# A change to a kernel

A Trainium2 kernel in raw Bass for eight cores. Each change is traced through the code before it is run; then its result is given, and at the end why.

## The inputs

From the reference program:

~~~python
kernel_name = 'mk_vit_tower_d2_tok_img256_r4_9b9c5b'
~~~

The reference program's inputs, by name, type and shape, before any split over the cores:

~~~text
x: float32 [64, 64, 64, 1]
L0_tok_p_w: float32 [32, 3]
L0_tok_p_b: float32 [32]
L0_tok_fw: float32 [4, 2, 32, 32, 12, 12, 2]
L0_tok_w1_w: float32 [4, 32, 32]
L0_tok_w1_b: float32 [4, 32]
L0_tok_w2_w: float32 [4, 32, 32]
L0_tok_w2_b: float32 [4, 32]
L0_tok_q1_w: float32 [4, 32]
L0_tok_q1_b: float32 [4]
L0_tok_q2_w: float32 [1, 4]
L0_tok_q2_b: float32 [1]
L0_attn_W_Q: float32 [64, 64]
L0_attn_W_K: float32 [64, 64]
L0_attn_W_V: float32 [64, 64]
L0_ffn_gate_w: float32 [64, 8]
L0_ffn_gate_b: float32 [8]
L0_ffn_W1: float32 [8, 64, 128]
L0_ffn_b1: float32 [8, 128]
L0_ffn_W2: float32 [8, 128, 64]
L0_ffn_b2: float32 [8, 64]
L1_attn_Wq: float32 [64, 64]
L1_attn_Wk: float32 [64, 64]
L1_attn_Wv: float32 [64, 64]
L1_attn_Wo: float32 [64, 64]
L1_ffn_router_w: float32 [8, 64]
L1_ffn_w1: float32 [8, 64, 64]
L1_ffn_b1: float32 [8, 64]
L1_ffn_w2: float32 [8, 64, 64]
L1_ffn_b2: float32 [8, 64]
~~~

## The kernel

This version passes the check below. Parts that the changes do not touch are left out, as marked.

~~~python
import concourse.bass as bass
from concourse import mybir
from contextlib import ExitStack
import numpy as np
CORES = 8
B, S, C, L, M, MID = 64 // CORES, 64, 32, 4, 12, 4
BH, BQ = 2, 4
KX, KY = 2 * M, M
K4, KXI = 4, 6
KX3, KXP = 3, 2
KYG, J4 = 3, 4
OG, O4, Y32 = 8, 4, 32
OP, O2, KYP = 16, 2, 16
COLS = B * S
# ... lines 15 to 20 stand in the diff
GT = TILES * 128
STREAMS = 2
ST = TILES // STREAMS
SC = ST * 128
WARM_START, WARM_FIRST, WARM_SECOND, WARM_FILL = 6, 1, 3, 1
WARM_SHORT, WARM_NORM, WARM_ADD, WARM_EXPERTS = 2, 8, 16, 1
# ... lines 27 to 35 left out
H_SCALE = R_SCALE * Q_SCALE
FIRST = {"xT": (S, COLS), "first_y": (S, 2 * KY)}
# ... lines 38 to 47 stand in the diff
W64_N = sum(W64.values())
TOKEN = {"rope_cos": (128, D), "rope_sin": (128, D), "mask0": (128, 128), "mask1": (128, 128), "wv1_l": (64, 128), "wo1": (64, D),
         "gate_b": (128, E), "b1_0": (128, E), "b1_1": (128, E // 2)}
SPLIT = {"w64": (64, W64_N), "w2_0": (128, 512), "w2_1": (128, 512), "b2": (1, 2 * E * D)}
PACKS = {"first": FIRST, "fwd": FWD, "lift": LIFT, "rows": ROWS, "rest": REST, "half": HALF, "token": TOKEN, "split": SPLIT}
# ... lines 53 to 57 left out
def dft_constants():
    n = np.arange(S)
    kx = np.concatenate([np.arange(M), np.arange(S - M, S)])
    ky = np.arange(KY)
    rt = np.sqrt(S)
    wx = 2 * np.pi * np.outer(kx, n) / S
    wy = 2 * np.pi * np.outer(ky, n) / S
# ... lines 65 to 99 stand in the diff
    gl = np.ones((3, 2, MID, Y32))
    gl[1] = line.reshape(2, 1, Y32)
    gr = np.ones((3, S))
# ... lines 103 to 108 left out
    out = {n: np.ascontiguousarray(a, dtype=np.float32) for n, a in out.items()}
    for name, a in (("inv_x", inv_x), ("fwd_x", X_SCALE * fwd_x), ("inv_y", U_SCALE * inv_y.reshape(128, 256)), ("fwd_y", F_SCALE * fwd_y.reshape(128, 48))):
# ... lines 111 to 118 stand in the diff
    n = np.arange(S)
    inv_freq = (1.0 / np.float32(THETA) ** (np.arange(0, D, 2, dtype=np.float32) / np.float32(D))).astype(np.float32)
    ang = (n.astype(np.float32)[:, None] * inv_freq[None, :]).astype(np.float64)
    cos = np.repeat(np.cos(ang).T, 2, axis=0)
    sin = np.repeat(np.sin(ang).T, 2, axis=0)
# ... lines 124 to 132 left out
def allocate(nc, ctx, d):
    f32, f16 = mybir.dt.float32, mybir.dt.float16
    sb = lambda n, s, t=f32: ctx.enter_context(nc.sbuf_tensor(n, s, t))
# ... lines 136 to 145 left out
    t.modes = [sb(f"mode_weights{i}", [128, KYG, J4, KXI, 64]) for i in range(2)]
    t.s_bd = sb("s_block_diagonal", [128, KYG, J4, 64, KXI])
    t.s_acc = sb("s_spectrum", [KSLAB, KYG, J4, K4, C])
    t.d = sb("d_spectrum", [128, KYG, SLAB])
# ... lines 150 to 156 stand in the diff
    t.gs = [sb(f"gs_{i}", [128, BQ, 2, KY, C], f16) for i in "hl"]
    t.q = [sb(f"q_{i}", [128, 2, OP, MID, Y32], f16) for i in "hl"]
    t.q_full = sb("q_full", [128, OP, MID, Y32])
    t.acc = sb("head_acc", [128, 2, COLS])
    t.g0 = sb("image_y_spectrum", [128, BQ, 2, KY])
# ... lines 162 to 193 left out
def build_program(nc, d, out):
    f32 = mybir.dt.float32
    ALU, ACT, X_AXIS = mybir.AluOpType, mybir.ActivationFunctionType, mybir.AxisListType.X
    with ExitStack() as ctx:
# ... lines 198 to 212 stand in the diff
        ld_token, ld_split = sem("token_constants_loaded"), sem("token_weights_loaded")
        ld_modes = [[sem(f"mode_weights{i}_{g}_loaded") for g in range(KYG)] for i in range(2)]
        zeroed, bd_zeroed = sem("y_places_zeroed"), sem("block_diagonal_zeroed")
# ... lines 216 to 223 left out
        tr_ps, bd_act, bd_dve = sem("s_transposed"), sem("s_placed_by_act"), sem("s_placed_by_dve")
        mix_ps, p_act, p_dve = sem("modes_mixed"), sem("products_copied_by_act"), sem("products_copied_by_dve")
        y_ps, y_sb = [sem("products_transposed_" + k) for k in ("re", "im")], sem("y_combined")
        y_re = sem("y_real_weights")
        w1_ps, y_high, y_low = sem("w1_product"), sem("y_high"), sem("y_low")
        t_ps, t_high, t_low = sem("t_product"), sem("t_high"), sem("t_low")
        u_ps, r_high, r_low = sem("u_product"), sem("r_high"), sem("r_low")
        g_ps, g_high, g_low = sem("g_product"), sem("g_high"), sem("g_low")
        g_full, gp_high, gp_low = sem("g_copied"), sem("g_high_by_pool"), sem("g_low_by_pool")
        q_ps, q_out = sem("q_product"), sem("q_sums_copied")
        head_sum, head_relu, f_ps, tok_rdy = sem("head_sum"), sem("head_relu"), sem("head_product"), sem("tokens_ready")
        tw_split, wvo_ps, wvo_sb = sem("token_weights_split"), sem("wvo_product"), sem("wvo_split")
        ts = {n: sem("token_" + n) for n in ("bn", "var", "dev", "rstd", "x", "tr", "xh", "xl", "qk", "rope", "q", "k", "v", "vc", "sc", "att", "ctx", "h", "lg", "lgc",
                                             "gate_step", "shifted", "tanh", "hid", "high", "low", "y", "prod", "pair", "sum", "memset")}
        stored = sem("output_stored")
        GROUPS = KYG * KX3
        def products_copied(eng, l, n):
            if n % 2 == 0:
# ... lines 242 to 247 stand in the diff
            return QB if l < L - 1 else GB
        def experts_of(n):
            return (E, D, 0) if n == 0 else (E // 2, 2 * D, E)
        with nc.Block() as block:
            @block.sync
            def _(sp):
                sp.dma_start(t.pack["first"][:], d["first"]).then_inc(ld_first, 16)
# ... lines 255 to 261 left out
                sp.dma_start(t.pack["half"][:], d["half"]).then_inc(ld_half, 16)
# ... lines 263 to 267 left out
                for l in range(2, L):
                    for g in range(KYG):
                        sp.wait_ge(mix_ps, (l - 2) * GROUPS + KX3 * (g + 1))
# ... lines 271 to 274 left out
                sp.dma_start(out.rearrange("(q h) x y -> (h x) q y", h=BH), t.tok[:]).then_inc(stored, 16)
                sp.wait_ge(stored, 16)
            @block.gpsimd
            def _(pool):
                P = nc.gpsimd
                P.memset(t.s_bd[:], 0.0).then_inc(bd_zeroed, 1)
                pool.wait_ge(ld_rest, 16)
                pool.wait_ge(ar_sb, 1)
                def q_split(l):
# ... lines 284 to 287 left out
                    P.tensor_tensor(t.q_full[:], c["eye"][:, None, None, :].broadcast_to((128, OP, MID, Y32)),
                                    t.a_rep[:, :, l, :, None].broadcast_to((128, OP, MID, Y32)), ALU.mult).then_inc(q_step, 1)
# ... lines 290 to 292 left out
                    P.tensor_tensor(t.q[1][:, l % 2], t.q_full[:], t.q[0][:, l % 2], ALU.subtract).then_inc(q_rdy, 1)
                def g_split(l):
                    for n in range(GP):
# ... lines 296 to 298 left out
                        P.tensor_tensor(y_spectrum(t, 1, n), t.g_full[n % 2], y_spectrum(t, 0, n), ALU.subtract).then_inc(gp_low, 1)
                def head_share(l):
                    for h in range(2):
                        pool.wait_ge(q_out, 2 * (l - 1) + h + 1)
                        pool.wait_ge(acc_rdy, 2 * l)
                        P.tensor_tensor(t.acc[:, h], t.acc[:, h], t.q_sum[:, h], ALU.add).then_inc(acc_rdy, 1)
# ... lines 305 to 310 left out
                for h in range(2):
                    v = t.acc[:, h].rearrange("p (b x) -> p b x", x=S)
                    P.tensor_tensor(t.acc[:, h], t.acc[:, h], t.w_img[:, 0:1].broadcast_to((128, COLS)), ALU.mult).then_inc(acc_img, 1)
                    pool.wait_ge(acc_img, h + 1)
                    P.tensor_tensor(v, v, t.g2[:, None, S * h:S * h + S].broadcast_to((128, B, S)), ALU.add).then_inc(acc_rdy, 1)
# ... lines 316 to 321 left out
                count = [0]
                def step(ins):
                    count[0] += 1
                    ins.then_inc(tw_split, 1)
                    pool.wait_ge(tw_split, count[0])
# ... lines 327 to 348 left out
                def experts(n):
                    H, _, base = experts_of(n)
                    for k in range(H):
                        if k not in FULL[n]:
# ... lines 353 to 355 left out
                            P.tensor_tensor(t.hid_l[:, k % HID], t.hid[:, k % HID], t.hid_h[:, k % HID], ALU.subtract).then_inc(ts["low"], 1)
# ... lines 357 to 376 left out
                pool.wait_ge(ts["prod"], E + 3)
                P.tensor_tensor(t.prod[2][:, :, 0:D], t.prod[2][:, :, 0:D], t.prod[2][:, :, D:2 * D], ALU.add).then_inc(ts["pair"], 1)
# ... lines 379 to 387 stand in the diff
                for q in range(BQ):
                    last = mm(T0[:, 2 * KY * q:2 * KY * (q + 1)], c["xT"][:, 128 * q:128 * q + 128], c["first_y"], start=True, stop=True)
                last.then_inc(g0_ps, 1)
                keep_warm(WARM_FIRST)
# ... lines 392 to 398 left out
                def head_weights():
# ... lines 400 to 405 left out
                    mm(Q0[0:3, 256:384], c["p12"], c["q1a"], start=True, stop=True).then_inc(head_ps, 1)
                def head_spread():
                    pe.wait_ge(a_sb, 1)
                    mm(Q0[:, 256:512], c["odd_even"], t.a_mid[:], start=True, stop=True).then_inc(ar_ps, 1)
# ... lines 410 to 434 left out
                def mix(l, g):
                    pe.wait_ge(bd_act, 2 * (l * KYG + g + 1))
                    pe.wait_ge(bd_dve, 2 * (l * KYG + g + 1))
                    pe.wait_ge(ld_modes[l % 2][g], 16 * (l // 2 + 1))
                    for x3 in range(KX3):
                        if g == 1:
                            pe.wait_ge(bd_act, 2 * (l * KYG + x3 + 1))
                            pe.wait_ge(bd_dve, 2 * (l * KYG + x3 + 1))
# ... lines 443 to 449 left out
                def to_channels(l, g, k):
                    for x3 in range(KX3):
                        products_copied(pe, l, g * KX3 + x3)
                    products_copied(pe, l, KX3 + g if k == 0 else 2 * KX3 + g)
# ... lines 454 to 477 stand in the diff
                    if n == 1 and l == 0:
                        pe.wait_ge(grid_sb, 1)
                    elif n == 1 and l < L - 1:
                        pe.wait_ge(q_out, 2 * l)
                    elif n == 1:
                        pe.wait_ge(wvo_sb, 2)
                    for step, (a, b, k) in enumerate((a, b, k) for a, b in ((0, "h"), (0, "l"), (1, "h")) for k in range(2)):
                        if step == 4:
                            pe.wait_ge(t_low, l * OG // 2 + n // 2 + 1)
                        for i in range(2):
# ... lines 488 to 494 stand in the diff
                    if n >= 2:
                        pe.wait_ge(g_full, l * GP + n - 1)
                    for i in range(2):
                        pe.wait_ge(r_high, 2 * (l * OG + n) + i + 1)
                        for q in range(BQ):
                            o = GB[n % 2][:, 96 * q:96 * q + 96].rearrange("p (m o) -> p m o", o=O4)[:, :, O2 * i:O2 * i + O2]
                            for a, b in ((0, "h"), (0, "l"), (1, "h")):
                                if a == 1 and q == 0:
                                    pe.wait_ge(r_low, 2 * (l * OG + n) + i + 1)
                                last = mm(o, t.r[a][:, n, i, 128 * q:128 * q + 128], c["fwd_y_" + b], start=(a == 0 and b == "h"), stop=(a == 1))
                    last.then_inc(g_ps, 1)
                def q_product(l, n, pairs=(0, 1)):
                    first, final = n == 0 and l < L - 1, n == OG - 1 and l != L - 2
# ... lines 508 to 512 left out
                    pe.wait_ge(r_low, 2 * (l * OG + (n if l == L - 1 else OG - 1) + (0 if last_unit else 1)))
                    if last_unit:
                        pe.wait_ge(r_high, 2 * UNITS)
                    for i in pairs:
                        for step, (a, b) in enumerate(((0, 0), (0, 1), (1, 0))):
                            if last_unit and a == 1:
# ... lines 519 to 525 stand in the diff
                def d_product(l, g):
                    pe.wait_ge(g_low, l * (OG - GP))
                    pe.wait_ge(gp_low, l * GP)
# ... lines 529 to 535 left out
                for l in range(L):
# ... lines 537 to 561 left out
                    if l > 0:
                        fill(3)
# ... lines 564 to 571 stand in the diff
                    if l == 0:
                        pe.wait_ge(ld_half, 16)
# ... lines 574 to 576 left out
                    if l == L - 1:
                        pe.wait_ge(ld_token, 16)
                        mm(G0[:, 0:D], c["wv1_l"], c["wo1"], start=True, stop=True).then_inc(wvo_ps, 1)
# ... lines 580 to 608 left out
                def attention(n):
                    token_transposes(2 * n)
                    for s in range(STREAMS):
                        pe.wait_ge(ts["xl"], STREAMS * 2 * n + s + 1)
                        xs = t.xs[:, SC * s:SC * s + SC]
                        for o, name in ((UB[s], f"wqk{n}"), (GB[s], "wqks0"))[:2 - n]:
                            mm(o[:, 0:SC], w(name, 0), xs, start=True, stop=False)
                            mm(o[:, 0:SC], w(name, 1), xs, start=False, stop=True).then_inc(ts["qk"], 1)
# ... lines 617 to 631 left out
                    for s in range(STREAMS):
# ... lines 633 to 637 left out
                        last.then_inc(ts["ctx"], 1)
# ... lines 639 to 650 left out
                def experts(n):
                    H, W, base = experts_of(n)
                    def hidden(k):
                        if k >= RING:
                            pe.wait_ge(ts["high"], base + k - RING + 1)
                        mm(HID_BANKS[k % RING], w(f"w1_{n}", 0, k * 128, (k + 1) * 128), t.xs, start=True, stop=False)
                        mm(HID_BANKS[k % RING], w(f"w1_{n}", 1, k * 128, (k + 1) * 128), t.xs, start=False, stop=True).then_inc(ts["hid"], 1)
# ... lines 658 to 664 stand in the diff
                        if k >= Y_RING:
                            pe.wait_ge(ts["prod"], base + k - Y_RING + 1)
                        o = Y_BANKS[k % Y_RING][:, 0:TILES * W].rearrange("p (t w) -> p t w", t=TILES)
                        mm(o, t.ones[:], t.b2hl[:, n, None, k * W:(k + 1) * W].broadcast_to((33, TILES, W)), start=True, stop=False)
# ... lines 669 to 681 left out
                keep_warm(WARM_NORM)
                pe.wait_ge(tw_split, 13)
                pe.wait_ge(wvo_sb, 2)
                for n in range(2):
                    attention(n)
# ... lines 687 to 693 stand in the diff
                cp = ACT.Copy
                act.wait_ge(lift_zeroed, 2)
                act.dma_start(t.d[KY:3 * KY, 0], d["grid_spec"]).then_inc(ld_lift, 16)
                act.dma_start(t.pack["lift"][0:3 * KY], d["lift"]).then_inc(ld_lift, 16)
# ... lines 698 to 700 left out
                A(t.g0[:].rearrange("p q k y -> p (q k y)"), T0[:, 0:BQ * 2 * KY], cp).then_inc(g0_sb, 1)
                act.wait_ge(e_ps, 1)
                A(t.d[0:KY, 0], Q0[0:KY, 0:SLAB], cp).then_inc(e_sb, 1)
                def t_high_part(l, p):
# ... lines 705 to 708 left out
                    A(t.t1[0][:, n % 2].rearrange("p k (b x) -> p k b x", x=S), T[:].rearrange("p (b k x) -> p k b x", k=2, x=S), cp).then_inc(t_high, 1)
                for l in range(L):
                    if l > 0:
                        if l > 1:
                            act.wait_ge(acc_rdy, 2 * l)
                        for g in (0, 2):
                            act.wait_ge(d_ps, (l - 1) * KYG + g + 1)
                            A(t.d[:, g], LEFT[g][:, 0:SLAB], cp, scale=1 / (GS_SCALE * X_SCALE)).then_inc(d_sb[g], 1)
                    else:
                        act.wait_ge(bd_zeroed, 1)
# ... lines 719 to 725 stand in the diff
                    for g in range(KYG):
# ... lines 727 to 736 stand in the diff
                    t_high_part(l, 0)
# ... lines 738 to 751 stand in the diff
                            act.wait_ge(g_ps, l * OG + n)
                            g = GB[(n - 1) % 2][:, 0:BQ * 96].rearrange("p (n o) -> p n o", o=O4)
                            if n - 1 < GP:
                                if n >= 3:
                                    act.wait_ge(gp_low, l * GP + n - 2)
                                A(t.g_full[(n - 1) % 2], g, cp, scale=GS_SCALE / G_SCALE).then_inc(g_full, 1)
                            else:
                                A(y_spectrum(t, 0, n - 1), g, cp, scale=GS_SCALE / G_SCALE).then_inc(g_high, 1)
                for s in range(STREAMS):
                    for h in range(2):
                        act.wait_ge(head_sum, 2 * s + h + 1)
                        part = t.acc[:, h, SC * s:SC * s + SC]
                        A(part, part, ACT.Relu).then_inc(head_relu, 1)
                act.wait_ge(tw_split, 13)
                A(t.warm[:], t.warm[:], ACT.Gelu)
                def high_part(m):
                    for s in range(STREAMS):
                        act.wait_ge(ts["tr"], STREAMS * m + s + 1)
                        A(t.xs[0:64, SC * s:SC * s + SC], TB[s][0:64, 0:SC], cp).then_inc(ts["xh"], 1)
                def experts(n):
                    H, _, base = experts_of(n)
                    for k in range(H):
# ... lines 774 to 781 left out
                        if k == 0:
                            act.wait_ge(ts["shifted"], n + 1)
                            A(t.prob, t.prob, ACT.Tanh, scale=0.5 / POWER).then_inc(ts["tanh"], 1)
                for n in range(2):
                    high_part(2 * n)
                    if n == 1:
                        for s in range(STREAMS):
                            act.wait_ge(ts["qk"], 2 * STREAMS + s + 1)
                            A(t.q_t[:, SC * s:SC * s + SC], UB[s][0:64, 0:SC], cp).then_inc(ts["q"], 1)
                    act.wait_ge(ts["v"], n + 1)
                    A(t.v, Q0[:, 0:TILES * D], cp).then_inc(ts["vc"], 1)
# ... lines 793 to 795 left out
            def _(dve):
                V = nc.vector
                V.memset(t.zeros[:], 0.0).then_inc(warm, 1)
                V.memset(t.d[:, 0], 0.0).then_inc(lift_zeroed, 1)
# ... lines 800 to 806 stand in the diff
                    V.tensor_tensor(t.t1[1][:, n % 2].rearrange("p k (b x) -> p k b x", x=S), T[:].rearrange("p (b k x) -> p k b x", k=2, x=S),
                                    t.t1[0][:, n % 2].rearrange("p k (b x) -> p k b x", x=S), ALU.subtract).then_inc(t_low, 1)
                for l in range(L):
                    if l > 0:
# ... lines 811 to 813 left out
                        V.tensor_scalar(t.d[:, 1], LEFT[1][:, 0:SLAB], 1 / (GS_SCALE * X_SCALE), None, ALU.mult).then_inc(d_sb[1], 1)
                    for g in range(KYG):
                        dve.wait_ge(w2_ps, l * KYG + g + 1)
                        v = t.s_acc[:, g].rearrange("p j k i -> p (j k i)")
                        if l == 0:
                            V.tensor_copy(v, RIGHT[g][0:KSLAB, :]).then_inc(s_add, 1)
                        else:
                            V.tensor_tensor(v, v, RIGHT[g][0:KSLAB, :], ALU.add).then_inc(s_add, 1)
                    if l == 0:
                        dve.wait_ge(bd_zeroed, 1)
# ... lines 824 to 830 stand in the diff
                        V.tensor_scalar(t.q2c[:], c["eye"], c["q2s"], 1.0 / (H_SCALE * Q_SCALE), ALU.mult, ALU.mult).then_inc(q2_sb, 1)
                    for n in range(1, GROUPS, 2):
# ... lines 833 to 844 stand in the diff
                            V.tensor_tensor(t.gl[:], c["grid_l"].rearrange("p (h n) -> p h n", h=2), Q0[0:3, None, 256:384].broadcast_to((3, 2, 128)), ALU.mult).then_inc(head_w, 1)
# ... lines 846 to 855 stand in the diff
                        V.tensor_copy(t.g2[:], Q0[:, 128:256]).then_inc(grid_sb, 1)
                    if l == L - 1:
                        dve.wait_ge(wvo_ps, 1)
                        V.tensor_copy(t.wvo_h[:], G0[:, 0:D]).then_inc(wvo_sb, 1)
# ... lines 860 to 863 left out
                        V.tensor_tensor(t.wvo_l[0:64], G0[0:64, 0:D], t.wvo_h[0:64], ALU.subtract).then_inc(wvo_sb, 1)
                    for n in range(OG + 1):
# ... lines 866 to 872 stand in the diff
                            dve.wait_ge(g_high, l * (OG - GP) + n - GP)
                            V.scalar_tensor_tensor(y_spectrum(t, 1, n - 1), GB[(n - 1) % 2][:, 0:BQ * 96].rearrange("p (n o) -> p n o", o=O4), GS_SCALE / G_SCALE,
                                                   y_spectrum(t, 0, n - 1), ALU.mult, ALU.subtract).then_inc(g_low, 1)
                dve.wait_ge(q_ps, UNITS)
                dve.wait_ge(acc_rdy, 2 * (L - 1))
                for s in range(STREAMS):
                    for h in range(2):
                        part = t.acc[:, h, SC * s:SC * s + SC]
                        V.tensor_tensor(part, part, QB[h][:, SC * s:SC * s + SC], ALU.add).then_inc(head_sum, 1)
# ... lines 882 to 886 left out
                def layernorm(m):
                    for s in range(STREAMS):
                        part = slice(ST * s, ST * s + ST)
                        if m == 0:
                            dve.wait_ge(f_ps, s + 1)
                            V.tensor_scalar(t.tok[:, part].rearrange("p q y -> p (q y)"), UB[s][:, 0:ST * D], c["q2b"], None, ALU.add).then_inc(tok_rdy, 1)
                            dve.wait_ge(tok_rdy, s + 1)
                        elif m % 2:
                            n = m // 2
                            dve.wait_ge(ts["ctx"], STREAMS * n + s + 1)
                            V.tensor_tensor(t.tok[:, part], t.tok[:, part], GB[s][:, 0:ST * D].rearrange("p (t n) -> p t n", t=ST), ALU.add).then_inc(ts["h"], 1)
# ... lines 898 to 900 left out
                        count = 2 * TILES * m + 2 * ST * s
                        for k in range(ST * s, ST * s + ST):
                            V.bn_stats(t.stats[:, k], t.tok[:, k]).then_inc(ts["bn"], 1)
                        dve.wait_ge(ts["bn"], count + ST)
                        for k in range(ST * s, ST * s + ST):
                            V.bn_aggr(t.mv[:, k], t.stats[:, k]).then_inc(ts["bn"], 1)
                        dve.wait_ge(ts["bn"], count + 2 * ST)
                        V.tensor_scalar(t.var_eps[:, part, None], t.mv[:, part, 1:2], EPS, None, ALU.add).then_inc(ts["var"], 1)
                    for s in range(STREAMS):
                        part = slice(ST * s, ST * s + ST)
                        V.tensor_tensor(t.x[:, part], t.tok[:, part], t.mv[:, part, 0:1].broadcast_to((128, ST, D)), ALU.subtract).then_inc(ts["dev"], 1)
                        dve.wait_ge(ts["dev"], STREAMS * m + s + 1)
                        dve.wait_ge(ts["rstd"], STREAMS * m + s + 1)
                        V.tensor_tensor(t.x[:, part], t.x[:, part], t.rstd[:, part, None].broadcast_to((128, ST, D)), ALU.mult).then_inc(ts["x"], 1)
                    for s in range(STREAMS):
                        dve.wait_ge(ts["xh"], STREAMS * m + s + 1)
                        V.tensor_tensor(t.xs[64:128, SC * s:SC * s + SC], TB[s][0:64, 0:SC], t.xs[0:64, SC * s:SC * s + SC], ALU.subtract).then_inc(ts["xl"], 1)
                def attention(n):
                    layernorm(2 * n)
                    for s in range(STREAMS):
                        part = slice(SC * s, SC * s + SC)
                        if n == 0:
                            for i, (dst, b, table) in enumerate(((t.rope_a, UB, "rope_cos"), (t.rope_b, GB, "rope_sin"))):
                                dve.wait_ge(ts["qk"], 2 * s + i + 1)
                                V.tensor_tensor(dst[:, part].rearrange("p (b x) -> p b x", x=S), b[s][:, 0:SC].rearrange("p (b x) -> p b x", x=S),
                                                c[table][:, None, :].broadcast_to((128, 2 * ST, S)), ALU.mult).then_inc(ts["rope"], 1)
                            dve.wait_ge(ts["rope"], 2 * (s + 1))
                            V.tensor_tensor(t.k_t[:, part], t.rope_a[64:128, part], t.rope_b[64:128, part], ALU.add).then_inc(ts["k"], 1)
                        else:
                            dve.wait_ge(ts["qk"], 2 * STREAMS + s + 1)
                            V.tensor_copy(t.k_t[:, part], UB[s][64:128, 0:SC]).then_inc(ts["k"], 1)
# ... lines 932 to 983 left out
                def weight(n, k, tiles=slice(0, TILES)):
# ... lines 985 to 990 left out
                    V.tensor_tensor(o, y, g.broadcast_to(tuple(y.shape)), ALU.mult).then_inc(ts["prod"], 1)
# ... lines 992 to 1028 left out
                for i in range(2):
                    for s in range(STREAMS):
                        tiles = slice(ST * s, ST * s + ST)
                        dve.wait_ge(ts["sum"], SUMS + STREAMS * (i - 1) + s + 1 if i else SUMS)
                        V.tensor_tensor(t.tok[:, tiles], t.tok[:, tiles], t.prod[3][:, tiles, D * i:D * i + D], ALU.add).then_inc(ts["sum"], 1)
                for i, k in enumerate((0, 2)):
                    dve.wait_ge(ts["pair"], 6 + i)
# ... lines 1036 to 1044 stand in the diff
    return t.gs[half][:, :, :, :, O4 * n:O4 * n + O4].rearrange("p q k y o -> p (q k y) o")
def token_layout(g):
    f = lambda a: np.ascontiguousarray(a, dtype=np.float32)
# ... lines 1048 to 1066 left out
    o["b2"] = f(np.concatenate([g["L0_ffn_b2"].reshape(1, -1), g["L1_ffn_b2"].reshape(1, -1)], 1))
    return o | token_constants()
def weight_layout(inp):
    p_w, p_b, fw = inp["L0_tok_p_w"], inp["L0_tok_p_b"], inp["L0_tok_fw"]
# ... lines 1071 to 1081 stand in the diff
    o["bias_rows"] = np.concatenate([p_b.reshape(1, -1), b2[:L - 1].reshape(1, -1), b1.reshape(1, -1)], 1)
    o["bias_s"] = np.concatenate([p_b[None], b2]).T
    w = fw.transpose(0, 1, 4, 2, 5, 6, 3).reshape(L, K4, KXI, C, KY, 2, C)
    o["w_modes"] = np.ascontiguousarray(w.transpose(0, 1, 3, 4, 2, 5, 6).reshape(L * 128, KY * KXI * 64))
# ... lines 1086 to 1104 left out
def kernel(**inputs):
# ... lines 1106 to 1112 left out
    for core in range(CORES):
        own = shared | {"xT": x[core].transpose(3, 0, 1, 2).reshape(S, COLS)}
# ... lines 1115 to 1122 left out
~~~

## The check

Each version is built for the chip and then run in the instruction-level simulator with its race detector on. The run must end, and the outputs must be finite and agree with the reference within bounds. A version can fail by a data race, a semaphore race, a deadlock, NaN or inf, wrong values, a read of memory that it has not written, or a refusal by the build. The simulator fills memory that was never written with NaN and refuses most reads of bytes that still belong to an earlier tile.

## Change 1, to the kernel above

~~~diff
--- before.py
+++ after.py
@@ -15,6 +15,9 @@
 SLAB = K4 * 2 * B * KXI
 KSLAB = SLAB // K4
 ROW = O4 * KY
+J2, JP = 2, 2
+KY_ORDER = [J4 * g + J2 * p + j for p in range(JP) for g in range(KYG) for j in range(J2)]
+PAIRS = B // 2
 PADDED = 64
 LO = 64
 D, E, TILES = 64, 8, 4
@@ -38,10 +41,10 @@
 FWD = {"fwd_x_f": (128, 192), "ident": (128, 128)}
 LIFT = {"lift": (3 * KY, KYG * 128)}
 ROWS = {"dc_s": (1, KSLAB), "dc_y": (1, 128), "bias_rows": (1, 2 * L * C)}
-REST = {"w2_bd": (128, 3 * 128), "w1_bd": (128, L * 128),
+REST = {"w2_bd": (128, 3 * 128), "w1_bd": (128, L * 64),
         "q1a": (33, 128), "p0": (33, 1), "p12": (33, 3), "bias_s": (32, 5), "grid_l": (3, 256), "grid_r": (3, S),
         "w2_c": (32, L * C), "q1_t": (32, MID), "odd_even": (32, 128), "own_pair": (32, OP), "eye": (128, Y32), "q2s": (128, 1), "q2b": (128, 1)}
-HALF = {"inv_x_h": (112, 128), "inv_x_l": (112, 128), "inv_y_h": (128, 256), "inv_y_l": (128, 256),
+HALF = {"inv_x_h": (128, 128), "inv_x_l": (128, 128), "inv_y_h": (128, 256), "inv_y_l": (128, 256),
         "fwd_y_h": (128, 48), "fwd_y_l": (128, 48), "fwd_x_h": (128, 192), "fwd_x_l": (128, 192)}
 W64 = {"wqk0": 128, "wqks0": 128, "wv0": 64, "gate_w0": E, "w1_0": E * 128, "wqk1": 128, "gate_w1": E, "w1_1": E * D}
 W64_AT = {n: sum(list(W64.values())[:k]) for k, n in enumerate(W64)}
@@ -65,35 +68,35 @@
     cx, sx, cy, sy = np.cos(wx) / rt, np.sin(wx) / rt, np.cos(wy) / rt, np.sin(wy) / rt
     twice = np.where(ky == 0, 1.0, 2.0)[:, None]
     c4, s4 = cx.reshape(K4, KXI, S), sx.reshape(K4, KXI, S)
-    fwd_x = np.zeros((BH, S, 2, K4, 2, BH, KXI))
+    fwd_x = np.zeros((BH, S, 2, K4, BH, 2, KXI))
     for b in range(BH):
-        fwd_x[b, :, 0, :, 0, b], fwd_x[b, :, 1, :, 0, b] = c4.transpose(2, 0, 1), s4.transpose(2, 0, 1)
-        fwd_x[b, :, 0, :, 1, b], fwd_x[b, :, 1, :, 1, b] = -s4.transpose(2, 0, 1), c4.transpose(2, 0, 1)
+        fwd_x[b, :, 0, :, b, 0], fwd_x[b, :, 1, :, b, 0] = c4.transpose(2, 0, 1), s4.transpose(2, 0, 1)
+        fwd_x[b, :, 0, :, b, 1], fwd_x[b, :, 1, :, b, 1] = -s4.transpose(2, 0, 1), c4.transpose(2, 0, 1)
     fwd_x = fwd_x.reshape(128, 192)
     order = lambda a: a.reshape(K4, KX3, KXP, S).transpose(1, 2, 0, 3)
-    inv_x = np.zeros((KX3, KXP, K4, 2, 2, S))
-    inv_x[:, :, :, 0, 0], inv_x[:, :, :, 1, 0] = order(cx), -order(sx)
-    inv_x[:, :, :, 0, 1], inv_x[:, :, :, 1, 1] = order(sx), order(cx)
+    inv_x = np.zeros((KX3, KXP, 2, K4, 2, S))
+    inv_x[:, :, 0, :, 0], inv_x[:, :, 1, :, 0] = order(cx), -order(sx)
+    inv_x[:, :, 0, :, 1], inv_x[:, :, 1, :, 1] = order(sx), order(cx)
     inv_x = T_SCALE * inv_x.reshape(ROW, 2 * S)
     inv_y = np.zeros((OP // O4, O2, KYP, 2, 2, O2, Y32))
     fwd_y = np.zeros((2, O2, Y32, 2, KY, O2))
     for o in range(O2):
         for h in range(2):
             y = slice(h * Y32, (h + 1) * Y32)
-            inv_y[:, o, :KY, 0, h, o] = (twice * cy)[:, y]
-            inv_y[:, o, :KY, 1, h, o] = -(twice * sy)[:, y]
+            inv_y[:, o, :KY, 0, h, o] = (twice * cy)[KY_ORDER, y]
+            inv_y[:, o, :KY, 1, h, o] = -(twice * sy)[KY_ORDER, y]
             fwd_y[h, o, :, 0, :, o] = cy[:, y].T
             fwd_y[h, o, :, 1, :, o] = -sy[:, y].T
     out = {"first_y": np.concatenate([cy.T, -sy.T], 1), "fwd_x_f": fwd_x}
     line = np.linspace(0.0, 1.0, S)
-    grid = np.zeros((2, KY, K4, 2, B, KXI))
+    grid = np.zeros((2, KY, K4, B, 2, KXI))
     for g, image in enumerate((np.broadcast_to(line[:, None], (S, S)), np.broadcast_to(line[None, :], (S, S)))):
         f = (cx - 1j * sx) @ image @ (cy - 1j * sy).T
         f = f.reshape(K4, KXI, KY).transpose(2, 0, 1)
-        grid[g, :, :, 0], grid[g, :, :, 1] = f.real[:, :, None], f.imag[:, :, None]
+        grid[g, :, :, :, 0], grid[g, :, :, :, 1] = f.real[:, :, None], f.imag[:, :, None]
     out["grid_spec"] = grid.reshape(2 * KY, SLAB)
-    dc_s = np.zeros((2, B, KXI))
-    dc_s[0, :, 0] = S
+    dc_s = np.zeros((B, 2, KXI))
+    dc_s[:, 0, 0] = S
     dc_y = np.zeros((2, PADDED))
     dc_y[:, 0] = S
     out["dc_s"], out["dc_y"] = dc_s.reshape(1, -1), dc_y.reshape(1, -1)
@@ -111,8 +114,8 @@
         hi = a.astype(np.float16)
         lo = (a - hi.astype(np.float64)).astype(np.float16)
         if name == "inv_x":
-            gap, zero = np.zeros((LO - ROW, 2 * S), np.float16), np.zeros((LO, 2 * S), np.float16)
-            hi, lo = np.concatenate([hi, gap, hi]), np.concatenate([lo, zero])
+            gap = np.zeros((LO - ROW, 2 * S), np.float16)
+            hi, lo = (np.concatenate([a, gap, a, gap]) for a in (hi, lo))
         out[name + "_h"], out[name + "_l"] = hi, lo
     return out
 def token_constants():
@@ -150,7 +153,7 @@
     t.q_sum = t.d[:].rearrange("p g n -> p (g n)")[:, 0:2 * COLS].rearrange("p (h n) -> p h n", h=2)
     t.p = sb("mode_products", [128, KYG, KX3, 256])
     t.y = sb("y_spectrum", [128, KYG, B, PADDED])
-    t.ys = sb("y_split", [128, B, C, KYP], f16)
+    t.ys = [sb(f"y_split_{i}", [128, PAIRS, C, KYP], f16) for i in "hl"]
     t.zeros = sb("zeros", [128, 1], f16)
     t.t1 = [sb(f"t1_{i}", [128, 2, 2, COLS], f16) for i in "hl"]
     t.r = [sb(f"r_{i}", [128, OG, 2, COLS], f16) for i in "hl"]
@@ -198,15 +201,14 @@
         sem = lambda n: ctx.enter_context(nc.semaphore(n))
         t = allocate(nc, ctx, d)
         c = t.c
-        T = ctx.enter_context(nc.psum_tensor("bank_t", [128, 2 * COLS], f32))
-        U0, U1, G0, G1, Q0, Q1 = (ctx.enter_context(nc.psum_tensor("bank_" + n, [128, COLS], f32)) for n in ("u0", "u1", "g0", "g1", "q0", "q1"))
-        T0, T1 = T[:, 0:COLS], T[:, COLS:2 * COLS]
-        LEFT, RIGHT = (T0, T1, U0[:]), (U1[:], G0[:], G1[:])
-        W1_BANKS = (T0, U1[:], T1, G0[:])
+        T, U, G = (ctx.enter_context(nc.psum_tensor("bank_" + n, [128, 2 * COLS], f32)) for n in "tug")
+        Q0, Q1 = (ctx.enter_context(nc.psum_tensor("bank_" + n, [128, COLS], f32)) for n in ("q0", "q1"))
+        (T0, T1), (U0, U1), (G0, G1) = ((x[:, 0:COLS], x[:, COLS:2 * COLS]) for x in (T, U, G))
+        LEFT, RIGHT = (T0, T1, U0), (U1, G0, G1)
         MIX = (RIGHT, LEFT, RIGHT)
-        TB, UB, GB, QB = (T0, T1), (U0, U1), (G0, G1), (Q0, Q1)
+        TB, UB, GB, QB = (T0, T1), (U0, U1), (G0, G1), (Q0[:], Q1[:])
         FULL = ((0, 1, 4, 6, 7), (0, 1, 2, 3))
-        HID_BANKS, Y_BANKS = (T0, T1, U0[:]), (U1, G0, G1, Q1)
+        HID_BANKS, Y_BANKS = (T0, T1, U0), (U1, G0, G1, Q1)
         UNITS = L * OG
         SUMS = 5
         ld_first, ld_fwd, ld_lift, ld_rest, ld_half, ld_img = (sem(n + "_loaded") for n in ("first", "fwd", "lift", "rest", "half", "head_images"))
@@ -242,6 +244,8 @@
                 eng.wait_ge(p_act, l * 5 + n // 2 + 1)
             else:
                 eng.wait_ge(p_dve, l * 4 + n // 2 + 1)
+        def w1_out(q):
+            return (T, U, G)[q % 3][:].rearrange("p (j n) -> p j n", j=JP)[:, :, 0:C * KY // JP].rearrange("p j (o n) -> p o j n", o=C)
         def u_banks(l, n):
             if n % 2 == 0:
                 return UB
@@ -379,9 +383,9 @@
             @block.tensor
             def _(pe):
                 mm, tr = nc.tensor.matmul, nc.tensor.transpose
-                def keep_warm(count, bank=Q1):
+                def keep_warm(count, bank=Q1[:]):
                     for _ in range(count):
-                        mm(bank[:], t.zeros[:].broadcast_to((128, 128)), t.zeros[:].broadcast_to((128, COLS)), start=True, stop=True)
+                        mm(bank, t.zeros[:].broadcast_to((128, 128)), t.zeros[:].broadcast_to((128, COLS)), start=True, stop=True)
                 pe.wait_ge(warm, 1)
                 keep_warm(WARM_START)
                 pe.wait_ge(ld_first, 16)
@@ -454,24 +458,29 @@
                     for x3 in range(KX3):
                         last = tr((LEFT, RIGHT)[k][g][:, 128 * x3:128 * x3 + 128], t.p[:, g, x3, 128 * k:128 * k + 128], c["ident"])
                     last.then_inc(y_ps[k], 1)
-                def w1_mix(l, bp):
+                def w1_mix(l, q):
                     pe.wait_ge(y_sb, 2 * (l + 1) * KYG)
-                    o = W1_BANKS[bp][:, 0:C * KY].rearrange("p (o y) -> p o y", y=KY)
+                    if q == 3:
+                        pe.wait_ge(y_low, l * PAIRS + 1)
                     for g in range(KYG):
-                        last = mm(o[:, :, J4 * g:J4 * g + J4], t.y[:, g, 2 * bp:2 * bp + 2].rearrange("p b n -> p (b n)"), c["w1_bd"][:, 128 * l:128 * l + 128], start=True, stop=(g > 0))
-                        if g == 0:
-                            last = mm(o[:, :, 0], c["dc_y"], c["bias_rows"][:, C * (L + l):C * (L + l) + C], start=False, stop=True)
+                        for p in range(JP):
+                            own = slice(64 * p, 64 * p + 64)
+                            last = mm(w1_out(q)[:, :, p, J2 * g:J2 * g + J2], t.y[own, g, 2 * q:2 * q + 2].rearrange("p b n -> p (b n)"), c["w1_bd"][own, 64 * l:64 * l + 64],
+                                      start=True, stop=(g + p > 0))
+                            if g + p == 0:
+                                mm(w1_out(q)[:, :, 0, 0], c["dc_y"][0:64], c["bias_rows"][0:64, C * (L + l):C * (L + l) + C], start=False, stop=True)
                     last.then_inc(w1_ps, 1)
                 def t_product(l, p):
                     if p > 0:
                         pe.wait_ge(t_low, l * OG // 2 + p)
-                    for b in range(B):
-                        if p == 0 and b % 4 == 0:
-                            pe.wait_ge(y_low, l * B + b + 2)
-                        elif p == 0:
-                            pe.wait_ge(y_low, l * B + b + 1)
-                        for i in range(2):
-                            last = mm(T[:, 128 * b:128 * b + 128], t.ys[0:112, b, 8 * p:8 * p + 8].rearrange("p a n -> p (a n)"), c["inv_x_h" if i == 0 else "inv_x_l"], start=(i == 0), stop=(i == 1))
+                    else:
+                        pe.wait_ge(y_low, (l + 1) * PAIRS)
+                    for q in range(PAIRS):
+                        for step, (a, i) in enumerate(((0, "h"), (0, "l"), (1, "h"))):
+                            for h in range(2):
+                                half = slice(64 * h, 64 * h + 64)
+                                last = mm(TB[h][:, 128 * q:128 * q + 128], t.ys[a][half, q, 8 * p:8 * p + 8].rearrange("p a n -> p (a n)"), c["inv_x_" + i][half],
+                                          start=(step == 0), stop=(step == 2))
                     last.then_inc(t_ps, 1)
                 def u_product(l, n):
                     pe.wait_ge(t_high, l * OG // 2 + n // 2 + 1)
@@ -488,7 +497,7 @@
                             if step == 0 and n >= 2:
                                 pe.wait_ge(r_low, 2 * (l * OG + n - 2) + i + 1)
                             own = slice(32 * (2 * (n % 2) + i), 32 * (2 * (n % 2) + i) + 32)
-                            last = mm(u_banks(l, n)[i][:], c["inv_y_" + b][own, 128 * k:128 * k + 128], t.t1[a][own, n // 2 % 2, k], start=(step == 0), stop=(step == 5))
+                            last = mm(u_banks(l, n)[i], c["inv_y_" + b][own, 128 * k:128 * k + 128], t.t1[a][own, n // 2 % 2, k], start=(step == 0), stop=(step == 5))
                             if step == 5:
                                 last.then_inc(u_ps, 1)
                 def g_product(l, n):
@@ -519,7 +528,7 @@
                                 pe.wait_ge(r_low, 2 * (l * OG + n) + i + 1)
                             for h in range(2):
                                 half = slice(64 * h, 64 * h + 64)
-                                last = mm(QB[h][:], t.q[b][half, l % 2, 2 * n + i].rearrange("p m y -> p (m y)"), t.r[a][half, n, i],
+                                last = mm(QB[h], t.q[b][half, l % 2, 2 * n + i].rearrange("p m y -> p (m y)"), t.r[a][half, n, i],
                                           start=(first and i == 0 and step == 0), stop=(final and i == 1 and step == 2))
                     if 1 in pairs:
                         last.then_inc(q_ps, 1)
@@ -564,8 +573,8 @@
                     if l == 0:
                         head_weights()
                         keep_warm(WARM_SECOND)
-                    for bp in range(B // 2):
-                        w1_mix(l, bp)
+                    for q in range(PAIRS):
+                        w1_mix(l, q)
                     if l == 0:
                         head_spread()
                     fill(2)
@@ -658,7 +667,7 @@
                     for k in range(RING):
                         hidden(k)
                     pe.wait_ge(ts["lgc"], n + 1)
-                    keep_warm(WARM_EXPERTS, Q0)
+                    keep_warm(WARM_EXPERTS, Q0[:])
                     for k in range(H):
                         if k + RING < H:
                             hidden(k + RING)
@@ -687,7 +696,7 @@
                     gate(n)
                     experts(n)
                     if n == 0:
-                        keep_warm(WARM_ADD, Q0)
+                        keep_warm(WARM_ADD, Q0[:])
             @block.scalar
             def _(act):
                 A = nc.scalar.activation
@@ -719,7 +728,7 @@
                     for g in range(KYG):
                         act.wait_ge(tr_ps, l * KYG + g + 1)
                         for k in (0, 1):
-                            A(placed(t, g, k), LEFT[g][C * k:C * k + C, 0:J4 * KSLAB].rearrange("p (j n) -> p j n", j=J4), cp).then_inc(bd_act, 1)
+                            A(placed(t, g, k), LEFT[g][C * k:C * k + C, 0:J4 * KSLAB].rearrange("p (j n x) -> p j n x", j=J4, x=KXI), cp).then_inc(bd_act, 1)
                     for n in range(0, GROUPS, 2):
                         act.wait_ge(mix_ps, l * GROUPS + n + 1)
                         A(t.p[:, n // KX3, n % KX3], MIX[n // KX3][n % KX3][:, 0:256], cp).then_inc(p_act, 1)
@@ -727,10 +736,10 @@
                         act.wait_ge(y_ps[0], l * KYG + g + 1)
                         if l == 0:
                             act.wait_ge(zeroed, 1)
-                        A(t.y[:, g, :, 0:ROW].rearrange("p b (x c) -> p x c b", c=2), LEFT[g][:, 0:B * ROW].rearrange("p (x c b) -> p x c b", c=2, b=B), cp).then_inc(y_re, 1)
-                    for b in range(B):
-                        act.wait_ge(w1_ps, l * B // 2 + b // 2 + 1)
-                        A(t.ys[0:ROW, b, :, 0:KY], W1_BANKS[b // 2][64 * (b % 2):64 * (b % 2) + ROW, 0:C * KY].rearrange("p (a n) -> p a n", n=KY), cp).then_inc(y_high, 1)
+                        A(t.y[:, g, :, 0:ROW].rearrange("p b (x n) -> p x b n", n=2 * K4), LEFT[g][:, 0:B * ROW].rearrange("p (x b n) -> p x b n", b=B, n=2 * K4), cp).then_inc(y_re, 1)
+                    for q in range(PAIRS):
+                        act.wait_ge(w1_ps, l * PAIRS + q + 1)
+                        A(y_split(t, 0, q), w1_out(q), cp).then_inc(y_high, 1)
                     if l == 0:
                         act.wait_ge(ar_ps, 1)
                         A(t.a_rep[:].rearrange("p o l m -> p (o l m)"), Q0[:, 256:512], cp).then_inc(ar_sb, 1)
@@ -738,14 +747,14 @@
                     if 0 < l < L - 1:
                         act.wait_ge(q_ps, l * OG)
                         for h in range(2):
-                            A(t.q_sum[:, h], QB[h][:], cp).then_inc(q_out, 1)
+                            A(t.q_sum[:, h], QB[h], cp).then_inc(q_out, 1)
                     for n in range(OG + 1):
                         if n < OG:
                             for h in range(2):
                                 act.wait_ge(u_ps, 2 * (l * OG + n) + h + 1)
                                 if l > 0 and h == 0:
                                     act.wait_ge(q_ps, (l - 1) * OG + n + 1)
-                                A(t.r[0][:, n, h], u_banks(l, n)[h][:], ACT.Relu).then_inc(r_high, 1)
+                                A(t.r[0][:, n, h], u_banks(l, n)[h], ACT.Relu).then_inc(r_high, 1)
                         if n % 2 == 0 and n // 2 + 1 < OG // 2:
                             t_high_part(l, n // 2 + 1)
                         if n >= 1 and l < L - 1:
@@ -800,7 +809,8 @@
                 V.memset(t.pack["lift"][:], 0.0).then_inc(lift_zeroed, 1)
                 V.memset(t.pack["rows"][:], 0.0).then_inc(rows_zeroed, 1)
                 V.memset(t.y[:], 0.0)
-                V.memset(t.ys[:][:], 0.0).then_inc(zeroed, 1)
+                V.memset(t.ys[0][:], 0.0)
+                V.memset(t.ys[1][:], 0.0).then_inc(zeroed, 1)
                 def t_low_part(l, p):
                     n = l * OG // 2 + p
                     dve.wait_ge(t_high, n + 1)
@@ -824,7 +834,7 @@
                     for g in range(KYG):
                         dve.wait_ge(tr_ps, l * KYG + g + 1)
                         for k in (2, 3):
-                            V.tensor_copy(placed(t, g, k), LEFT[g][C * k:C * k + C, 0:J4 * KSLAB].rearrange("p (j n) -> p j n", j=J4)).then_inc(bd_dve, 1)
+                            V.tensor_copy(placed(t, g, k), LEFT[g][C * k:C * k + C, 0:J4 * KSLAB].rearrange("p (j n x) -> p j n x", j=J4, x=KXI)).then_inc(bd_dve, 1)
                     if l == 0:
                         dve.wait_ge(ld_rest, 16)
                         V.tensor_reduce(c["p12"][0:32, 2:3], c["bias_s"], X_AXIS, ALU.add).then_inc(bias_sum, 1)
@@ -833,12 +843,12 @@
                         dve.wait_ge(mix_ps, l * GROUPS + n + 1)
                         V.tensor_copy(t.p[:, n // KX3, n % KX3], MIX[n // KX3][n % KX3][:, 0:256]).then_inc(p_dve, 1)
                     for g in range(KYG):
-                        y = t.y[:, g, :, 0:ROW].rearrange("p b (x c) -> p x b c", c=2)
-                        im = RIGHT[g][:, 0:B * ROW].rearrange("p (x c b) -> p x c b", c=2, b=B)
+                        y = t.y[:, g, :, 0:ROW].rearrange("p b (x c k) -> p x b c k", c=2, k=K4)
+                        im = RIGHT[g][:, 0:B * ROW].rearrange("p (x b c k) -> p x b c k", b=B, c=2, k=K4)
                         dve.wait_ge(y_ps[1], l * KYG + g + 1)
                         dve.wait_ge(y_re, l * KYG + g + 1)
                         for k, sign in ((0, ALU.subtract), (1, ALU.add)):
-                            V.tensor_tensor(y[:, :, :, k], y[:, :, :, k], im[:, :, 1 - k], sign).then_inc(y_sb, 1)
+                            V.tensor_tensor(y[:, :, :, k], y[:, :, :, k], im[:, :, :, 1 - k], sign).then_inc(y_sb, 1)
                         if l == 0 and g == KYG - 1:
                             dve.wait_ge(head_ps, 1)
                             V.tensor_scalar(t.w_img[:], Q0[:, 0:1], H_SCALE, None, ALU.mult).then_inc(head_w, 1)
@@ -846,10 +856,9 @@
                             dve.wait_ge(a_ps, 1)
                             V.tensor_tensor(t.a_mid[:].rearrange("p (u n) -> p u n", u=OP), Q0[0:C, None, 384:384 + L * MID].broadcast_to((C, OP, L * MID)),
                                             c["own_pair"][:, :, None].broadcast_to((C, OP, L * MID)), ALU.mult).then_inc(a_sb, 1)
-                    for b in range(B):
-                        dve.wait_ge(y_high, l * B + b + 1)
-                        V.tensor_tensor(t.ys[LO:LO + ROW, b, :, 0:KY], W1_BANKS[b // 2][64 * (b % 2):64 * (b % 2) + ROW, 0:C * KY].rearrange("p (a n) -> p a n", n=KY),
-                                        t.ys[0:ROW, b, :, 0:KY], ALU.subtract).then_inc(y_low, 1)
+                    for q in range(PAIRS):
+                        dve.wait_ge(y_high, l * PAIRS + q + 1)
+                        V.tensor_tensor(y_split(t, 1, q), w1_out(q), y_split(t, 0, q), ALU.subtract).then_inc(y_low, 1)
                     t_low_part(l, 0)
                     if l == 0:
                         dve.wait_ge(grid_ps, 1)
@@ -866,7 +875,7 @@
                         if n < OG:
                             for h in range(2):
                                 dve.wait_ge(r_high, 2 * (l * OG + n) + h + 1)
-                                V.scalar_tensor_tensor(t.r[1][:, n, h], u_banks(l, n)[h][:], 0.0, t.r[0][:, n, h], ALU.max, ALU.subtract).then_inc(r_low, 1)
+                                V.scalar_tensor_tensor(t.r[1][:, n, h], u_banks(l, n)[h], 0.0, t.r[0][:, n, h], ALU.max, ALU.subtract).then_inc(r_low, 1)
                         if n % 2 == 0 and n // 2 + 1 < OG // 2:
                             t_low_part(l, n // 2 + 1)
                         if n - 1 >= GP and l < L - 1:
@@ -1036,9 +1045,12 @@
                     dve.wait_ge(ts["sum"], SUMS + 2 * STREAMS + i)
                     V.tensor_tensor(t.tok[:], t.tok[:], t.prod[k][:, :, 0:D], ALU.add).then_inc(ts["sum"], 1)
 def slab(bank, q):
-    return bank[:, 0:SLAB].rearrange("p (a n) -> p a n", n=B * KXI)[:, :, BH * KXI * q:BH * KXI * (q + 1)]
+    first = 4 * (q % 2) + q // 2
+    return bank[:, 0:SLAB].rearrange("p (k b n) -> p k b n", k=K4, b=B)[:, :, first:first + 3:2]
 def placed(t, g, k):
-    return t.s_bd[C * k:C * k + C, g, :, 16 * k:16 * k + 16].rearrange("p j n x -> p j (n x)")
+    return t.s_bd[C * k:C * k + C, g].rearrange("p j (n k) x -> p j n k x", k=K4)[:, :, :, k]
+def y_split(t, half, q):
+    return t.ys[half][:, q, :, 0:KY].rearrange("p o (j n) -> p o j n", j=JP)
 def weighted(t, n, k):
     return t.prod[k % HID][:, :, D * (k // HID):D * (k // HID) + D] if n == 0 else t.prod[k]
 def y_spectrum(t, half, n):
@@ -1071,11 +1083,11 @@
     w1, b1, w2, b2 = inp["L0_tok_w1_w"], inp["L0_tok_w1_b"], inp["L0_tok_w2_w"], inp["L0_tok_w2_b"]
     q1, q1b, q2, q2b = inp["L0_tok_q1_w"], inp["L0_tok_q1_b"], inp["L0_tok_q2_w"], inp["L0_tok_q2_b"]
     o = dft_constants() | token_layout(inp)
-    w2_bd, w1_bd = np.zeros((J4, C, L - 1, J4, C), np.float32), np.zeros((J4, C, L, C, J4), np.float32)
+    w2_bd, w1_bd = np.zeros((J4, C, L - 1, J4, C), np.float32), np.zeros((J4, C, L, C, J2), np.float32)
     lift = np.zeros((3, KYG, J4, KYG, J4, C), np.float32)
     for j in range(J4):
         w2_bd[j, :, :, j] = w2[:L - 1].transpose(2, 0, 1)
-        w1_bd[j, :, :, :, j] = w1.transpose(2, 0, 1)
+        w1_bd[j, :, :, :, j % J2] = w1.transpose(2, 0, 1)
         for g in range(KYG):
             lift[:, g, j, g, j] = p_w.T
     o["w2_bd"], o["w1_bd"], o["lift"] = w2_bd.reshape(128, -1), w1_bd.reshape(128, -1), lift.reshape(3 * KY, KYG * 128)
~~~

### Trace

1. The hunks, in order:
- Constants `J2, JP`, `KY_ORDER` and `PAIRS` = 4 appear.
- `REST["w1_bd"]` goes from L·128 to L·64 columns; `inv_x_*` grows from 112 to 128 rows.
- `fwd_x`, `grid` and `dc_s` put the batch slot before re/im; `inv_x` puts re/im before K4; `inv_y` rows follow `KY_ORDER`.
- The inverse-x halves become [a, gap, a, gap].
- `t.ys` becomes two tiles [128, 4, 32, 16].
- PSUM becomes three two-bank tensors T, U, G plus Q0 and Q1; bank names become views.
- `w1_out` and `y_split` are new; `w1_mix`, `t_product`, `keep_warm`, `placed`, `slab`, the ACT and DVE copies, and the counts on `y_high`, `y_low` change.
- The host's `w1_bd` uses `j % J2`.

2. PSUM space. T, U and G are [128, 1024] fp32, 4 KiB each, which is two banks; Q0 and Q1 are one each. 3·2+2 = 8 banks, exactly PSUM. `T0 = x[:, 0:COLS]` is 512 fp32, one bank. The views are sliced as the tensors were (`RIGHT[g][0:KSLAB, :]`, `QB[h][:, ...]`). `keep_warm` now passes `bank` bare: the default is `Q1[:]`, and both printed callers with a bank pass `Q0[:]`. Calls in left-out lines cannot be checked.

3. Spectrum column order. SLAB = 4·2·8·6 = 384. `fwd_x` columns per y part are (K4, BH, 2, KXI) = 96. `slab` gives [p, 4, 2, 12], steps 96, 24, 1, also 96 elements in the same order. Question: does the slice run out? For q=3, first = 4·1+1 = 5, slice 5:8:2 gives 5 and 7; b has 8 entries, so it fits. q=0 gives 0,2; q=1 gives 4,6; q=2 gives 1,3. Every slot is taken once.

4. Does the slot order come back to the true batch? `t_product` takes pair q, half h, so slot 2q+h, and writes `TB[h][:, 128*q:...]`, position 4h+q in T. `t_high_part` reads T as "(b k x)", so position is the COLS batch. Batch 2q' lies at slot 2·(2q' mod 4) + (2q')//4 = 4·(q' mod 2) + q'//2, which is `first`; batch 2q'+1 lies at first+2. Example: batch 5 has position 5 = h 1, q 1, slot 3; `slab` q'=2 gives slots 1 and 3. The permutation is undone.

5. Through the mix. `dc_s` as (B, 2, KXI) and `grid` as (K4, B, 2, KXI) match d's columns. The 96 rows of `s_acc` are now (b, ri, x). The copy reads "p (j n x)" with n=16, giving [32, 4, 16, 6]; `placed` splits 64 as (n k) and picks k, also [32, 4, 16, 6]. Column = (2b+ri)·4+k. Are off-diagonal places still zero? Partition block k writes only columns with that k, and `P.memset(t.s_bd[:], 0.0)` zeroes all of it first. The lines forming the mix's stationary operand are left out; s_bd's shape is unchanged.

6. After the product transposes, columns are (x 6, b 8, c 2, k 4). ACT's "p (x b n)" with n=8 fills y rows x·8+4c+k. DVE's `y[:, :, :, k]` and `im[:, :, :, 1 - k]` are both [128, 6, 8, 4], one PSUM input and one SBUF input, and combine re − im[1], then im + im[0]. `inv_x` rows (KX3, KXP, 2, K4) give the same 48-row order. Rows 48..63 of y stay zero from `V.memset(t.y[:], 0.0)`.

7. `w1_mix` shapes. `w1_out` is [128, 32, 2, 6], steps 6, 512, 1. For p, g the output is [128, 32, 2]; the moving operand `w1_bd[own, 64*l:64*l+64]` has (o, j2) = 64 columns; the stationary operand is 64 partitions × 128 columns. Partitions 0..63 are j=0,1 and 64..127 are j=2,3, as `j % J2` is filled. Stored index is 6p+2g+j, which is `KY_ORDER`: entry 6 is p=1, g=0, j=0, ky 2. `inv_y` uses `[KY_ORDER, y]`, while `fwd_y`, on the way out, stays natural. The bias goes to index 0, ky 0.

8. Do two row tiles meet in one bank? The Trainium skill's PSUM page warns that TensorE writes from different row tiles into one bank collide. p=0 writes T0/U0/G0 and p=1 writes T1/U1/G1. The bias is cut to `c["dc_y"][0:64]`, the row tile of p=0, and goes to the p=0 bank. In `t_product` half h writes `TB[h]`. No bank is shared between the halves.

9. Written bits. A `start=True` clears the whole bank. In p=0's bank the order is g=0 product, bias (`start=False`, bits just set, adds), then g=1, g=2 on other columns with nothing left to accumulate. p=1's bank only overwrites. In `t_product` all three steps of pair q end in each bank before pair q+1 starts. `dc_y` needs 64 partitions; `V.memset(t.pack["rows"][:], 0.0)` zeroes the whole pack, though its partition count is in left-out lines.

10. Reuse of banks. q = 0,1,2,3 writes T, U, G, T. Before q=0, `pe.wait_ge(y_sb, 2 * (l + 1) * KYG)` closes the reads of LEFT (DVE waited `y_re`) and RIGHT. Before q=3, `y_low` ≥ 4l+1: DVE's subtraction of q=0 is complete, and it waited `y_high` ≥ 4l+1, so ACT's read is complete. `t_product` p=0 waits 4(l+1), so T's second contents are read as well, and later writes of U and G behind it are covered. Layer 3: q=3 waits 13, the end waits 16; totals agree. ACT and DVE never share a bank here: DVE reads pair q only after ACT's copy, while ACT moves to another tensor.

11. Can the new wait in q=3 deadlock? At l=0 DVE, before its y_low loop, waits `head_ps` and `a_ps`. `head_ps` comes from `head_weights()`, issued before `w1_mix`. The producer of `a_ps` is in left-out lines; `head_spread`, after the loop, waits on `a_sb` and so is not shown to be that producer. ACT's `ar_ps` wait stands after its pair loop. No cycle shows in printed lines.

12. `ys` contents. Both tiles are memset, the second with `zeroed`; DVE's queue is strict FIFO, and ACT waits `zeroed` at l=0. Columns 12..15 stay zero; rows 48..63 receive zero products against zero gap rows. Size is 2·4096 = 8192 B, as before. Terms hi·h, hi·l, lo·h remain, so the accuracy is that of the split before. ACT and DVE read two banks in one operand; the Trainium skill's errata page allows reading several PSUM banks in one instruction.

13. Weighing: no fault survives. The riskiest access is `w1_out(3)` rewriting T while pairs are still being read, closed by `pe.wait_ge(y_low, l * PAIRS + 1)`; what remains open is the left-out `a_ps` producer, and bank arguments, the mix's stationary operand and the partition count of the rows pack in left-out lines. The forecast is that the version passes.

Verdict before the run: it passes the check (chance of passing: 86 in 100).

### Result

The version passed the check.

## Why change 1 passed

A near version failed with a data race:

~~~text
PsumBankConflict: PSUM bank conflict (core 0): Activation READ(bank_u) and the earlier PE WRITE(bank_u) both use PSUM bank 2, partitions 0-31, and nothing orders them: the earlier instruction is PE instruction #163 and engine Activation is only synchronized with PE instructions through #157.
Prior Instruction I-500 :  PE Matmult out=[dt.float32@bank_u_set+196:[[1024, 128], [6, 32], [1, 2]]] in=[dt.float32@pack_rest_set+384:[[1407, 64], [1, 64]], dt.float32@y_spectrum_set+1152:[[1536, 64], [1, 128]]] start_tensor_calc=True stop_tensor_calc=True tile_size=(64, 128) tile_position=(0, 0) 
[cut]
~~~

From that version to this one:

~~~diff
--- before.py
+++ after.py
@@ -246,5 +246,5 @@
                 eng.wait_ge(p_dve, l * 4 + n // 2 + 1)
         def w1_out(q):
-            return (U, G)[q // 2][:].rearrange("p (j n) -> p j n", j=JP)[:, :, C * KY // JP * (q % 2):C * KY // JP * (q % 2 + 1)].rearrange("p j (o n) -> p o j n", o=C)
+            return (T, U, G)[q % 3][:].rearrange("p (j n) -> p j n", j=JP)[:, :, 0:C * KY // JP].rearrange("p j (o n) -> p o j n", o=C)
         def u_banks(l, n):
             if n % 2 == 0:
@@ -461,4 +461,6 @@
                 def w1_mix(l, q):
                     pe.wait_ge(y_sb, 2 * (l + 1) * KYG)
+                    if q == 3:
+                        pe.wait_ge(y_low, l * PAIRS + 1)
                     for g in range(KYG):
                         for p in range(JP):
@@ -472,10 +474,8 @@
                     if p > 0:
                         pe.wait_ge(t_low, l * OG // 2 + p)
+                    else:
+                        pe.wait_ge(y_low, (l + 1) * PAIRS)
                     for q in range(PAIRS):
                         for step, (a, i) in enumerate(((0, "h"), (0, "l"), (1, "h"))):
-                            if p == 0 and step == 0:
-                                pe.wait_ge(y_high, l * PAIRS + q + 1)
-                            elif p == 0 and a == 1:
-                                pe.wait_ge(y_low, l * PAIRS + q + 1)
                             for h in range(2):
                                 half = slice(64 * h, 64 * h + 64)
~~~

The easiest place to break is the bank that one pair's reader shares with the next pair's writer. `w1_out` gives pairs 0, 1 and 2 a tensor each, T, U and G, through `(T, U, G)[q % 3]`. Only pair 3 returns to T, behind `pe.wait_ge(y_low, l * PAIRS + 1)`. DVE's subtraction of pair 0 follows ACT's copy through `y_high`, so that one wait covers both reads. `t_product` then overwrites T behind `pe.wait_ge(y_low, (l + 1) * PAIRS)`.

The near version used `(U, G)[q // 2]`, with pairs 0 and 1 in different columns of U. The message's write at offset 196 is 192 + 4, and its y operand at 1152 is 1024 + 128: pair 1, g = 2, p = 0. That is the sixth of seven matmuls, so #163 puts pair 0's last at #157, exactly where ACT is synchronized. The reader is thus ACT's copy of pair 0, since its copy of pair 1 waits on `w1_ps` until all of pair 1 is written; it meets pair 1 in bank 2, U's first bank.

The deciding rule is in the message and the Trainium skill's PSUM page: two engines unordered on one bank and quadrant conflict, whatever columns they touch. The skill page reports this as a collision on trn2; neither version is shown run on a chip.

The trace in hindsight. The forecast was right. Step 10 decided it: it walked T, U, G, T, gave pair 3 the count 4l + 1, and noted that ACT moves to another tensor while DVE still reads; the near version loses that property. The clash that the message names is the matching one on PE's side, where PE writes pair 1 into U while ACT still reads pair 0 there. Recounted, 13 and 16 at layer 3 hold, as do the slots 0,2 / 4,6 / 1,3 / 5,7 of step 3, `KY_ORDER`'s entry 6 and the 8192 bytes of step 12.



Steps 2, 5, 9 and 11 rested partly on left-out lines: bank arguments, the mix's stationary operand, the partition count of the rows pack, and the producer of `a_ps`. The pass settles these for the simulator.

To carry over. When matmul outputs are repacked into fewer or wider PSUM tensors, list for each trip the bank and quadrants written and those still being read by other engines; disjoint columns do not separate them, so each reuse of a bank and quadrant must be ordered after every such read, as here by a wait on a last reader that itself waited for the other.
